# Graph layer: edge-count aggregation, linear attention and a routed feed-forward block

A Trainium2 kernel in raw Bass, and a series of changes to it. Each change is traced through the code, then its result is given.

The kernel runs one graph-network layer on 1250 nodes padded to ten tiles of 128 rows, with hand-placed SBUF buffers and hand-written semaphores. Edges are turned into count matrices in 40 windows of 32 destination rows: VectorE writes one-hot pairs into a ring of 26 slots plus two slots for the remainder, and TensorE multiplies them into one of three PSUM banks. For each window ScalarE copies the bank into `cw0`, VectorE writes the remainder into `cw1`, GpSimd adds both into `acc`, and SP stores both to DRAM, each in three slots. Counting semaphores (`hot_ready`, `hot_used`, `rest_ready`, `rest_used`, `cnt_ready`, `chi_out`, `clo_out`, `acc_step`) order these steps, interleaved with the first matrix products. Weight panels and activations are split into a high and a low part before they are multiplied.

## The inputs

The reference program's inputs, by name, type and shape:

~~~text
x: float32 [1250, 1024]
src: int32 [20000]
dst: int32 [20000]
L0_gnn_W: float32 [1024, 1024]
L0_gnn_b: float32 [1024]
L0_mix_Wq: float32 [1024, 1024]
L0_mix_bq: float32 [1024]
L0_mix_Wk: float32 [1024, 1024]
L0_mix_bk: float32 [1024]
L0_mix_Wv: float32 [1024, 1024]
L0_mix_bv: float32 [1024]
L0_mix_Wo: float32 [1024, 1024]
L0_mix_bo: float32 [1024]
L0_mix_P: float32 [16, 64, 64]
L0_ffn_Wg: float32 [8, 1024, 128]
L0_ffn_Wu: float32 [8, 1024, 128]
L0_ffn_Wd: float32 [8, 128, 1024]
L0_ffn_Wr: float32 [1024, 8]
L0_ffn_temperature: float32 [1]
~~~

## The kernel

This version passes the check below. Parts that the changes do not touch are left out, as marked.

~~~python
from contextlib import ExitStack
import concourse.bass as bass
import numpy as np
from concourse import mybir
F32 = mybir.dt.float32
F32R = mybir.dt.float32r
F16 = mybir.dt.float16
I32 = mybir.dt.int32
ALU = mybir.AluOpType
ACT = mybir.ActivationFunctionType
AX_X = mybir.AxisListType.X
RMAX = bass.bass_isa.ReduceOp.max
P = 128
N = 1250
D = 1024
NT = (N + P - 1) // P
NP = NT * P
NL = NT // 2
KC = D // P
W = D // 2
BANK = 512
HD = 64
E_EDGES = 20000
NCH = (E_EDGES + 4 * P - 1) // (4 * P) * 4
WIN = 32
NWIN = NP // WIN
SRCG = NP // 4
NCHX = NCH + WIN
RING = 26
SHIFT = SRCG - WIN
SHARE = [25, 11, 8, 7, 6, 6, 5, 5, 5, 5] + [4] * 7 + [3] * 22 + [1]
ORDER = list(range(NWIN - 1, -1, -1))
SEEN = [sum(SHARE[w] for w in ORDER[:s]) for s in range(NWIN + 1)]
NEXP = 8
XH = NEXP // 2
EPS = 1e-5
PIECE = 1024
NPIECE = 2 * KC * W // PIECE
EXACT_COUNT = 4096
ZONE_LOW = -1.31100973754
ZONE_HIGH = 1.1e-7
LOGIT_MIN = -80.0
CENTER = 0.36787944117144233
KB = 1024
BASE = 16512
OFF_A = BASE
OFF_B = OFF_A + 80 * KB
OFF_E = OFF_A + 64 * KB
OFF_AF = OFF_B + 64 * KB
OFF_AH = OFF_AF + 8 * KB
OFF_AL = OFF_AH + 8 * KB
OFF_TA = OFF_AL + 8 * KB
OFF_TB = OFF_TA + 8 * KB
OFF_OT = OFF_TB + 8 * KB
OFF_BIAS = OFF_OT + 8 * KB
OFF_STG = OFF_BIAS + 4 * KB
OFF_SM = OFF_STG + 10 * KB
def gps_layer(nc, x, src, dst, wk_nat, wq_nat, pbd, bk_col, bq_col, wv_pan, bv, wh_pan, bh, wo_t, bo,
              wgu_pan, wd_pan, wr_t, temp, out):
    ctx = ExitStack()
    with ctx:
        def at(name, shape, dt, off):
            return nc.alloc_sbuf_tensor_at(name, shape, dt, offset=off)
        def sem(name):
            return ctx.enter_context(nc.semaphore(name))
        def dram(name, shape, dt=F32):
            return nc.dram_tensor(name, shape, dt, kind="Internal").ap()
# ... lines 68 to 77 left out
        panA = [at("panA_hi", [P, 2, KC, W], F32R, OFF_A), at("panA_lo", [P, 2, KC, W], F32R, OFF_A + 32 * KB)]
        panB = [at("panB_hi", [P, 2, KC, W], F32R, OFF_B), at("panB_lo", [P, 2, KC, W], F32R, OFF_B + 32 * KB)]
        hp = [at("hp_hi", [P, NT, D], F32R, OFF_A), at("hp_lo", [P, NT, D], F32R, OFF_A + 40 * KB)]
        actF = at("actF", [P, 2, D], F32, OFF_AF)
# ... lines 82 to 92 left out
        def sm(name, cols, dt=F32, size=4):
            off = small[0]
            small[0] += (cols * size + 31) // 32 * 32
            return at(name, [P, cols], dt, off)
# ... lines 97 to 110 left out
        kvT = at("kvT", [P, 4, P], F32, OFF_TB + 2 * KB)
        w_s = [at(f"w_s{k}", [P, 4, D], F32, (OFF_A, OFF_B)[k // 2] + (16 + 32 * (k % 2)) * KB) for k in range(4)]
        xin = at("xin", [P, 4, D], F32, OFF_AL)
        pbd_s = at("pbd_s", [P, KC, P], F32, OFF_BIAS)
        size = {F32: 4, F32R: 4, I32: 4, F16: 2}
        def lay_out(items, start, stop):
            tensors = []
            for name, shape, dt in items:
                tensors.append(at(name, shape, dt, start))
                start += (int(np.prod(shape[1:])) * size[dt] + 31) // 32 * 32
            assert start <= stop
            return tensors
        srcI, dstI, d5I, d31I, d5F, d31F, srcF, srcG, dmin, cmin, cmax, cin, cx, row4 = lay_out((
            ("srcI", [P, NCH], I32), ("dstI", [P, NCH], I32), ("d5I", [P, NCH], I32), ("d31I", [P, NCH], I32),
            ("d5F", [P, NCH], F32), ("d31F", [P, NCH], F32), ("srcF", [P, NCH], F32), ("srcG", [P, NCH], F32),
            ("dmin", [P, NCH], F32), ("cmin", [P, 2], F32), ("cmax", [P, 2], F32), ("cin", [P, 2, NWIN], F32),
            ("cx", [P, 2, 2, NWIN], F32), ("row4", [1, 3, NWIN], F32)), OFF_AF, OFF_AH)
        qfold = at("qfold", [P, 4, W], F32, OFF_AH)
        (iota, iotaW, key1, key2, id16, idq, shifted, qmask, rowid, chunk, first2, share, rng, bkq, dtmp, fold, lnw,
         rest1, rest2, acc) = lay_out((
            ("iota", [P, SRCG], F16), ("iotaW", [P, NWIN], F32),
            ("key1", [P, NCHX], F32), ("key2", [P, NCHX], F32), ("id16", [P, P], F16), ("idq", [P, 4, P], F16),
            ("shifted", [P, SHIFT + 3 * WIN + SRCG], F16), ("qmask", [P, 4], F32), ("rowid", [P, NT], F32),
            ("chunk", [P, 2, 2], F32), ("first2", [NWIN, 2], F32), ("share", [1, NWIN], F32),
            ("rng", [1, 3, NWIN], I32), ("bkq", [P, 2 * KC], F32),
            ("dtmp", [P, 4, NT], F32), ("fold", [P, 2, W], F32), ("lnw", [P, 2, 20], F32),
            ("rest1", [P, 2, P], F16), ("rest2", [P, 2, SRCG], F16), ("acc", [P, SRCG], F32)), OFF_E, OFF_B)
        hot2e, cw0, cw1 = lay_out((("hot2e", [P, RING // 2, SRCG], F16), ("cw0", [P, 3, SRCG], F32R),
                                   ("cw1", [P, 3, SRCG], F32R)), OFF_B + 16 * KB, OFF_B + 32 * KB)
        hot2o, hot1 = lay_out((
            ("hot2o", [P, RING // 2, SRCG], F16), ("hot1", [P, RING, P], F16)),
            OFF_B + 48 * KB, OFF_B + 64 * KB)
        hot2 = (hot2e, hot2o)
        late = at("late", [P, 4, PIECE], F32, OFF_E)
        route_t = at("route_t", [P, 9, NT * NEXP], F32, OFF_TB + 4 * KB)
        r_inh, r_dist, r_zone, r_w, r_fb, r_c, r_eq, r_rank, r_mask = (route_t[:, k, :] for k in range(9))
        route_s = at("route_s", [P, 2, NT], F32, OFF_TB + 7 * KB)
        r_s, r_none = (route_s[:, k, :] for k in range(2))
        ps = nc.alloc_psum_tensor("ps", [P, 8 * BANK], F32)
        def bank(b, n=BANK):
            return ps[:, b * BANK:b * BANK + n]
        in_x = [sem(f"in_x{k}") for k in range(4)]
        in_fold = sem("in_fold")
        in_edges = sem("in_edges")
        in_small = sem("in_small")
        consts = sem("consts")
        ident_ok = sem("ident_ok")
        fold_mm = sem("fold_mm")
        fold_out = sem("fold_out")
        fold_lo = sem("fold_lo")
# ... lines 161 to 224 left out
        U = {"kv0": 0, "kv1": NT, "q": 2 * NT, "h": 3 * NT, "x": 4 * NT, "gu0": 5 * NT, "gu1": 6 * NT,
             "d": 7 * NT}
        V = {"kv0": 0, "m0": NT, "kv1": NT + 4, "m1": 2 * NT + 4, "q": 2 * NT + 8, "h": 3 * NT + 8,
             "x": 4 * NT + 8, "gu0": 5 * NT + 8, "gu1": 6 * NT + 8, "d": 7 * NT + 8}
        T = {"ln": 0, "q": 2 * NT, "x": 4 * NT, "gu0": 6 * NT, "gu1": 7 * NT}
        FIRST = {"kv0": NPIECE // 2, "kv1": NPIECE // 2}
        JOBS = ("kv0", "kv1", "q", "h", "x", "gu0", "gu1", "d")
        SP_PAIRS = ("x", "gu0")
        POOL_PAIRS = ("kv0", "kv1", "q", "h", "gu1", "d")
        def staged(name, k):
            if name == "x" and k % 4 >= 2:
                return outT[:, k % 4 - 2, :]
            if name == "gu0" and 2 <= k < 6:
                return late[:, k - 2, :]
            return stage[:, k % 2, :]
        def before(name, names=JOBS):
            return sum(NPIECE - FIRST.get(n, 0) for n in names[:names.index(name)]) - FIRST.get(name, 0)
        PANELS = {"kv0": panA, "kv1": panB, "q": panA, "h": panB, "x": panB, "gu0": panB, "gu1": panA,
                  "d": panB}
        LN_STEPS = 10
        X_STEPS = LN_STEPS + 3
        FOLD_BANK = (0, 3)
        CNT = 5
        NFOLD = 4 * KC + 4
        FOLD_START = (0, 0, 0, 5, 10, 15, 20, 26, 31, 36, 36)
        EDGE_CONV = 7
        EDGE_IN = 14 + 4 + 8
        EDGE_PAIR = EDGE_IN + 2
        EDGE_STEPS = EDGE_PAIR + 4
        CONSTS = 13 + 5 + len(set(SHARE))
        def window_bank(s):
            return bank(5 + s % 3, SRCG)
        def stored(s, sems):
            return sems[s % 3], 16 * (s // 3 + 1)
        block = ctx.enter_context(nc.Block())
        def tiles(eng, first=0, last=NL):
            with eng.Fori(first, last) as i:
                for p in range(2):
                    yield 2 * i + p, p, i
        def range_of(eng, row, w, low, high):
            return eng.value_load(rng[0:1, row, w:w + 1], min_val=low, max_val=high)
        def staggered(eng, front, back, extra=None):
            front(0, 0, 0)
            for t, p, i in tiles(eng, 0, NL - 1):
                front(t + 1, 1 - p, i + p)
                back(t, p, i)
                if extra:
                    extra(t, p)
            front(NT - 1, 1, NL - 1)
            back(NT - 2, 0, NL - 1)
            back(NT - 1, 1, NL - 1)
        @block.sync
        def _(sp):
            for s in tr_st:
                sp.sem_inc(s, 16)
            def load_act(source, t, u, p):
                sp.wait_ge(act_lo, u - 1)
                sp.dma_start(actF[:, p, :], source[t]).then_inc(act_in[p], 16)
            def load_bias(parts, v_before):
                if v_before:
                    sp.wait_ge(out_free, v_before + 2)
                n = D // len(parts)
                for k, part in enumerate(parts):
                    sp.dma_start(bias[:, k * n:(k + 1) * n], part.to_broadcast([P, n])).then_inc(bias_in, 16)
            mf = m_d.rearrange("h q k n -> h q (k n)")
            def load_pieces(name, first, second, start, stop, ahead):
# ... lines 291 to 298 left out
            sp.dma_start(wr[:], wr_t).then_inc(in_small, 16)
            sp.dma_start(tmp_t[:, 0:1], temp.to_broadcast([P, 1])).then_inc(in_small, 16)
            for t in range(NT):
                if t + 4 < NT:
# ... lines 303 to 313 left out
            for p in range(2):
                sp.wait_ge(fb_st[p], 16 * 2)
            sp.wait_ge(fold_mm, NFOLD)
            def store_window(s):
                t, k = ORDER[s] // 4, ORDER[s] % 4 * WIN
                for c, done, sems, target in ((cw0, chi_out, chi_st, chi_d), (cw1, clo_out, clo_st, clo_d)):
                    sp.wait_ge(done, s + 1)
                    sp.dma_start(target[t][k:k + WIN, :].rearrange("j (g c) -> g j c", g=4),
                                 c[:, s % 3, :].bitcast(F32)).then_inc(sems[s % 3], 16)
            for hf in range(2):
# ... lines 324 to 328 left out
                if hf == 0:
                    for u in (2, 3):
                        load_act(xnT_d, u, u, u % 2)
                    for s in range(NWIN):
                        u = s // 4 + 3 if s % 4 == 1 else 4
                        if s == 8 or s % 4 == 1 and 5 <= u <= NT + 1:
# ... lines 335 to 380 left out
            def load_counts(t, p):
                sp.dma_start(cHi[:, p].bitcast(F32), chi_d[:, :, bass.ds(t * P, P)].rearrange("c q r -> q c r"))\
                  .then_inc(chi_in[p], 16)
            def load_rest(t):
                sp.dma_start(cLo[:].bitcast(F32), clo_d[:, :, bass.ds(t * P, P)].rearrange("c q r -> q c r"))\
                  .then_inc(clo_in, 16)
# ... lines 387 to 389 left out
            def store_x(t, p):
                sp.wait_ge(c_free, t + 2)
                sp.dma_start(x1_d[t], tokA[:, p, :]).then_inc(x1_st[p], 16)
            def store_x2(t):
                sp.wait_ge(tp_out, 2 * t + T["x"] + 4)
                sp.dma_start(x2T_d[t], outT[:, 1, :]).then_inc(tr_st[1], 16)
# ... lines 396 to 424 left out
                def store_h(t, p):
                    sp.wait_ge(tp_out, t + T[name] + 3)
                    sp.dma_start(hT_d[t][:, hf * W:(hf + 1) * W], outT[:, p, 0:W]).then_inc(tr_st[p], 16)
# ... lines 428 to 444 left out
            for t, p, i in tiles(sp, 0, NL - 1):
                load_act(hT_d, t + 2, t + U["d"] + 2, p)
                sp.wait_ge(out_free, t + V["d"] + 3)
                sp.dma_start(out[t], tokA[:, p, :]).then_inc(o_st[p], 16)
                sp.wait_ge(o_st[p], 16 * i + 16)
                sp.dma_start(tokA[:, p, :], x1_d[t + 2]).then_inc(x1b_in[p], 16)
            for t in (NT - 2, NT - 1):
                sp.wait_ge(out_free, t + V["d"] + 3)
                sp.dma_start(out[t], tokA[:, t % 2, :]).then_inc(o_st[t % 2], 16)
            for p in range(2):
                sp.wait_ge(o_st[p], 16 * NL)
        @block.gpsimd
        def _(pool):
            for m in (ident, id16):
                pool.memset(m[:], 0.0).then_inc(ident_ok, 1)
            for m, value in ((idq, 0.0), (shifted, 0.0), (acc, 0.0), (qmask, 1.0), (key1, -1.0), (key2, -1.0),
                             (cmin, 1000.0), (cmax, -1.0), (ones, 1.0)):
                pool.memset(m[:], value).then_inc(consts, 1)
            pool.wait_ge(ident_ok, 2)
            for m in (ident, id16):
                pool.affine_select(out=m[:], in_=m[:], compare_op=ALU.not_equal, fill=1.0, base=0,
                                   pattern=[[-1, P]], channel_multiplier=1).then_inc(ident_ok, 1)
            pool.wait_ge(consts, 9)
            pool.wait_ge(ident_ok, 4)
            pool.affine_select(out=shifted[:], in_=shifted[:], compare_op=ALU.not_equal, fill=1.0, base=SHIFT,
                               pattern=[[-1, SHIFT + 3 * WIN + SRCG]], channel_multiplier=1).then_inc(consts, 1)
            pool.affine_select(out=qmask[:], in_=qmask[:], compare_op=ALU.is_ge, fill=0.0, base=0,
                               pattern=[[-WIN, 4]], channel_multiplier=1).then_inc(consts, 1)
            pool.wait_ge(consts, 11)
            pool.affine_select(out=qmask[:], in_=qmask[:], compare_op=ALU.is_ge, fill=0.0, base=WIN - 1,
                               pattern=[[WIN, 4]], channel_multiplier=-1).then_inc(consts, 1)
            pool.wait_ge(consts, 12)
            pool.tensor_tensor(idq[:], id16[:].unsqueeze(1).to_broadcast([P, 4, P]),
                               qmask[:].unsqueeze(2).to_broadcast([P, 4, P]), ALU.mult).then_inc(consts, 1)
            for m, pattern, base, channel in ((iota[:], [[1, SRCG]], 0, 0), (iotaW[:], [[1, NWIN]], 0, 0),
                                              (rowid[:], [[P, NT]], 0, 1), (chunk[:, :, 0], [[P, 2]], -1000, 1),
                                              (chunk[:, :, 1], [[P, 2]], 1, 1)):
                pool.iota(m, pattern, base=base, channel_multiplier=channel,
                          allow_small_or_imprecise_dtypes=True).then_inc(consts, 1)
            w = 0
            for n in sorted(set(SHARE), reverse=True):
                pool.memset(share[:, w:w + SHARE.count(n)], float(n)).then_inc(consts, 1)
                w += SHARE.count(n)
            def add_window(s):
                if s:
                    pool.wait_ge(acc_step, 2 * s)
                pool.wait_ge(chi_out, s + 1)
                pool.tensor_tensor(acc[:], acc[:], cw0[:, s % 3, :].bitcast(F32), ALU.add).then_inc(acc_step, 1)
                pool.wait_ge(acc_step, 2 * s + 1)
                pool.wait_ge(clo_out, s + 1)
                pool.tensor_tensor(acc[:], acc[:], cw1[:, s % 3, :].bitcast(F32), ALU.add).then_inc(acc_step, 1)
            def load_pair(name, first, second, after=None):
                n0, k0 = before(name), FIRST.get(name, 0)
                half = NPIECE // 2
                hi, lo = (m[:].rearrange("q a k n -> q (a k n)") for m in PANELS[name])
                def load(k, p):
                    source = first if k < half else second
                    at = k % half * PIECE
                    pool.dma_start(stage[:, p, :], source[:, at:at + PIECE]).then_inc(stg_in[p], 16)
                if n0 + k0:
                    pool.wait_ge(pan_lo, n0 + k0)
                for k in range(k0, k0 + 2):
                    load(k, k % 2)
                for k in range(k0, NPIECE):
                    p = k % 2
                    at = slice(k * PIECE, (k + 1) * PIECE)
                    pool.wait_ge(pan_hi, n0 + k + 1)
                    pool.tensor_tensor(lo[:, at], stage[:, p, :], hi[:, at].bitcast(F32),
                                       ALU.subtract).then_inc(pan_lo, 1)
                    if k + 2 < NPIECE:
                        pool.wait_ge(pan_lo, n0 + k + 1)
                        load(k + 2, p)
                    if after:
                        after(k)
            def split_rest(name):
                n0 = before(name)
                hi, lo = (m[:].rearrange("q a k n -> q (a k n)") for m in PANELS[name])
                for k in range(NPIECE):
                    at = slice(k * PIECE, (k + 1) * PIECE)
                    pool.wait_ge(pan_hi, n0 + k + 1)
                    pool.tensor_tensor(lo[:, at], staged(name, k), hi[:, at].bitcast(F32),
                                       ALU.subtract).then_inc(pan_lo, 1)
            qf = qfold_d.rearrange("h q k n -> h q (k n)")
            for n in range(2 * KC):
                pool.wait_ge(fold_out, n + 1)
                hi, lo = PANELS[f"kv{n // KC}"]
                pool.tensor_tensor(lo[:, 0, n % KC, :], fold[:, n % 2, :], hi[:, 0, n % KC, :].bitcast(F32),
                                   ALU.subtract).then_inc(fold_lo, 1)
            def between_pieces(k):
                add_window(k - FIRST["kv0"])
            load_pair("kv0", None, wv_pan[0], between_pieces)
            for s in range(4, NWIN):
                add_window(s)
            pool.wait_ge(acc_step, 2 * NWIN)
            pool.wait_ge(hot_used, SEEN[NWIN])
            for s in range(NWIN - 3, NWIN):
                pool.wait_ge(*stored(s, chi_st))
                pool.wait_ge(*stored(s, clo_st))
            load_pair("kv1", None, wv_pan[1])
            pool.wait_ge(dg_max, 1)
            pool.partition_all_reduce(degi[:, 1:2], degi[:, 0:1], P, RMAX).then_inc(dg_max, 1)
            pool.wait_ge(out_ready, 2 * V["m0"])
            for k in range(4):
                pool.wait_ge(fold_st[k], 16 * 4)
            load_pair("q", qf[0], qf[1])
# ... lines 550 to 557 left out
        def _(act):
# ... lines 559 to 564 left out
            def load_weights(k):
                act.dma_start(w_s[k][:], (wk_nat, wq_nat)[k // 2][:, k % 2 * 4:k % 2 * 4 + 4, :])\
                   .then_inc(in_w[k], 16)
            act.wait_ge(in_x[0], 16)
            load_weights(0)
            def to_outT(w, bank_no, p, col, k):
                act.wait_ge(tp_ready, w + 1)
                act.wait_ge(tr_st[p], 16 * k + 16)
                act.activation(outT[:, p, col:col + W], bank(6 + bank_no), ACT.Copy).then_inc(tp_out, 1)
            def fold_evac(n):
                act.wait_ge(fold_mm, n + 1)
                source = bank(FOLD_BANK[n % 2])
                if n < 2 * KC:
# ... lines 578 to 600 left out
            def split(u, p, k):
                act.wait_ge(act_in[p], 16 * k + 16)
                act.wait_ge(act_used, u + 1)
                act.activation(actH[:, p, :], actF[:, p, :], ACT.Copy).then_inc(act_hi, 1)
            def split_next(name, t, p, i):
                split(t + U[name] + 1, 1 - p, i + U[name] // 2 + p)
            def piece(name, k, p):
                hi = PANELS[name][0][:].rearrange("q a k n -> q (a k n)")
                if name in SP_PAIRS:
                    act.wait_ge(stg_sp[k], 16 * (SP_PAIRS.index(name) + 1))
                    act.activation(hi[:, k * PIECE:(k + 1) * PIECE], staged(name, k), ACT.Copy).then_inc(pan_hi, 1)
                    return
                n = before(name, POOL_PAIRS)
                act.wait_ge(stg_in[p], 8 * k + 8 * (1 - p) + 8 * n + 8)
                act.activation(hi[:, bass.ds(k * PIECE, PIECE)], stage[:, p, :], ACT.Copy).then_inc(pan_hi, 1)
            def ln1_sqrt(t):
                act.wait_ge(ln_step, LN_STEPS * t if t else LN_STEPS // 2)
                act.activation(lnw[:, t % 2, 15:16], lnw[:, t % 2, 14:15], ACT.Sqrt).then_inc(ln_sqrt, 1)
# ... lines 619 to 625 left out
                    fold_evac(n)
                for h in range(2):
                    to_outT(2 * t + h, h, t % 2, h * W, t // 2)
            for k in range(4):
                act.wait_ge(fold_st[k], 16 * 4)
            split(0, 0, 0)
            split_next("kv0", 0, 0, 0)
            def window(s):
                act.wait_ge(cnt_ready, s + 1)
                if s >= 3:
                    act.wait_ge(*stored(s - 3, chi_st))
                    act.wait_ge(acc_step, 2 * (s - 3) + 1)
                act.activation(cw0[:, s % 3, :], window_bank(s), ACT.Copy).then_inc(chi_out, 1)
            for k in range(FIRST["kv0"], NPIECE):
                piece("kv0", k, k % 2)
                window(k - FIRST["kv0"])
            for s in range(4, 8):
                window(s)
            for hf in range(2):
                name, nxt = (f"kv{hf}", ("kv1", "q")[hf])
                def features(t, p):
                    act.wait_ge(kb_ready, t + hf * NT + 1)
                    act.activation(tokB[:, p, 0:W], tokA[:, p, 0:W], ACT.Relu,
                                   scale=vscale[:, bass.ds(t, 1)]).then_inc(k_ready, 1)
                if hf == 0:
                    for t in range(NT - 1):
                        features(t, t % 2)
                        if t == 0:
                            split(2, 0, 1)
                        for s in range(4 * t + 4, 4 * t + 8) if t else ():
                            window(s)
                            if s % 4 == 0:
                                split(t + 2, t % 2, t // 2 + 1)
# ... lines 659 to 681 left out
                if hf == 0:
                    for k in range(FIRST["kv1"], NPIECE):
                        piece("kv1", k, k % 2)
                    act.wait_ge(dg, 1)
# ... lines 686 to 696 left out
            def q_transposed(t, p, i):
                for h in range(2):
                    to_outT(2 * t + T["q"] + h, h, p, h * W, i + NL)
# ... lines 700 to 702 left out
            def h_hi(t, p):
                act.wait_ge(out_free, t + V["h"] + 3)
                act.activation(hp_hi[:, bass.ds(t * D, D)], tokA[:, p, :], ACT.Copy,
                               scale=dis[:, bass.ds(t, 1)]).then_inc(hhi_ready, 1)
# ... lines 707 to 717 left out
            def x_tile(t, p, i):
                split_next("x", t, p, i)
            def x_transposed(t, p, i):
                act.wait_ge(z_ready, t + 1)
                for h in range(2):
                    to_outT(2 * t + T["x"] + h, h, 1, h * W, t + 2 * NL)
            def x_sqrt(t):
                act.wait_ge(x1s, X_STEPS * t + 1 + 3 + 5)
                act.activation(nrm[:, 1:2], nrm[:, 0:1], ACT.Sqrt).then_inc(x1_sqrt, 1)
# ... lines 727 to 760 left out
                def h_transposed(t, p, i):
                    to_outT(t + T[name], p, p, 0, i + (2 + hf) * NL + p * NT)
# ... lines 763 to 774 left out
        def _(dve):
# ... lines 776 to 778 left out
            def split(u, p, k):
                dve.wait_ge(act_in[p], 16 * k + 16)
                dve.wait_ge(act_hi, u + 1)
                dve.tensor_tensor(actL[:, p, :], actF[:, p, :], actH[:, p, :].bitcast(F32), ALU.subtract)\
                   .then_inc(act_lo, 1)
            def split_next(name, t, p, i):
                split(t + U[name] + 1, 1 - p, i + U[name] // 2 + p)
            def refine(value, y, t, out_y, step, s):
                dve.tensor_tensor(t, y, y, ALU.mult).then_inc(step, 1)
                dve.wait_ge(step, s + 1)
                dve.tensor_tensor(t, t, value, ALU.mult).then_inc(step, 1)
                dve.wait_ge(step, s + 2)
                dve.tensor_scalar(t, t, -0.5, 1.5, ALU.mult, ALU.add).then_inc(step, 1)
                dve.wait_ge(step, s + 3)
                dve.tensor_tensor(out_y, y, t, ALU.mult).then_inc(step, 1)
                dve.wait_ge(step, s + 4)
            def layernorm(xin, target, step, s, root, n, done, before_second=None):
# ... lines 796 to 807 left out
                refine(nrm[:, 0:1], nrm[:, 2:3], nrm[:, 3:4], nrm[:, 4:5], step, s + 6)
                dve.tensor_scalar(target, xin, mv[:, 0:1], nrm[:, 4:5], ALU.subtract, ALU.mult).then_inc(done, 1)
            es = [0]
            def edge(ins):
                ins.then_inc(edge_step, 1)
                es[0] += 1
                dve.wait_ge(edge_step, es[0])
# ... lines 815 to 833 left out
            def ln1(t):
                if t + 1 < NT:
                    ln1_stats(t + 1)
                ln1_normalise(t)
# ... lines 838 to 843 left out
            edge(dve.tensor_copy(d5F[:], d5I[:]))
            edge(dve.tensor_scalar(dmin[:], d5F[:], 0.0, 1000.0, ALU.is_lt, ALU.mult))
            edge(dve.tensor_tensor(dmin[:], dmin[:], d5F[:], ALU.add))
            edge(dve.tensor_scalar(d31I[:], dstI[:], WIN - 1, None, ALU.bitwise_and))
            edge(dve.tensor_copy(d31F[:], d31I[:]))
            assert es[0] == EDGE_CONV
            dve.wait_ge(consts, CONSTS)
            edge(dve.tensor_scalar(vscale[:], rowid[:], float(N), 1.0 / HD ** 0.5, ALU.is_lt, ALU.mult))
            edge(dve.tensor_scalar(srcG[:], srcF[:], float(SRCG), None, ALU.is_ge))
            for g in (2, 3):
                edge(dve.scalar_tensor_tensor(out=srcG[:], in0=srcF[:], scalar=float(g * SRCG), in1=srcG[:],
                                              op0=ALU.is_ge, op1=ALU.add))
            edge(dve.scalar_tensor_tensor(out=key2[:, 0:NCH], in0=srcG[:], scalar=-float(SRCG), in1=srcF[:],
                                          op0=ALU.mult, op1=ALU.add))
            edge(dve.scalar_tensor_tensor(out=key1[:, 0:NCH], in0=srcG[:], scalar=float(WIN), in1=d31F[:],
                                          op0=ALU.mult, op1=ALU.add))
            edge(dve.scalar_tensor_tensor(out=key1[:, 0:NCH], in0=d5F[:], scalar=512.0, in1=key1[:, 0:NCH],
                                          op0=ALU.mult, op1=ALU.add))
            ln1(4)
            ln1(5)
# ... lines 864 to 867 left out
            for a in range(2):
                edge(dve.tensor_scalar(cin[:, a, :], iotaW[:], cmin[:, a:a + 1], None, ALU.is_ge))
                edge(dve.scalar_tensor_tensor(out=cin[:, a, :], in0=iotaW[:], scalar=cmax[:, a:a + 1],
                                              in1=cin[:, a, :], op0=ALU.is_le, op1=ALU.mult))
                for j in range(2):
                    edge(dve.tensor_scalar(cx[:, a, j, :], cin[:, a, :], chunk[:, a, j:j + 1], None, ALU.mult))
            assert es[0] == EDGE_IN
            ln1(6)
            dve.wait_ge(range_mm, 2)
            edge(dve.tensor_reduce(first2[:, 0:1], bank(2)[0:NWIN, 0:2 * P], AX_X, ALU.min))
            edge(dve.tensor_reduce(first2[:, 1:2], bank(2)[0:NWIN, 2 * P:4 * P], AX_X, ALU.max))
            assert es[0] == EDGE_PAIR
            ln1(7)
            dve.wait_ge(range_mm, 3)
            edge(dve.tensor_scalar(row4[:, 0, :], bank(4)[0:1, 0:NWIN], 1000.0, float(NCH - 1), ALU.add, ALU.min))
            edge(dve.tensor_tensor(row4[:, 1, :], row4[:, 0, :], share[:], ALU.add))
            edge(dve.scalar_tensor_tensor(out=row4[:, 2, :], in0=row4[:, 1, :], scalar=1.0,
                                          in1=bank(4)[0:1, NWIN:2 * NWIN], op0=ALU.add, op1=ALU.max))
            edge(dve.tensor_copy(rng[:], row4[:]))
            assert es[0] == EDGE_STEPS
# ... lines 888 to 895 left out
            def hot_pair(target1, target2, w, column, ready):
                dve.tensor_scalar(target1, iota[:, 0:P], key1[:, column], -512.0 * w, ALU.subtract, ALU.is_equal)
                dve.tensor_scalar(target2, iota[:], key2[:, column], None, ALU.is_equal).then_inc(ready, 1)
            made = [0]
            firsts = {}
            def one_hots(upto):
                while made[0] < upto:
                    n = made[0]
                    s = max(k for k in range(NWIN) if SEEN[k] <= n)
                    w = ORDER[s]
                    if n == SEEN[s]:
                        firsts[s] = range_of(dve, 0, w, 0, NCH - 1)
                    if n >= RING:
                        dve.wait_ge(hot_used, n - RING + 1)
                    hot_pair(hot1[:, n % RING, :], hot2[n % 2][:, n % RING // 2, :], w,
                             bass.ds(firsts[s] + (n - SEEN[s]), 1), hot_ready)
                    made[0] += 1
            def rest(s):
                w, p = ORDER[s], s % 2
                start = range_of(dve, 1, w, 1, NCHX - 2)
                stop = range_of(dve, 2, w, 2, NCHX - 1)
                with dve.Fori(start, stop) as j:
                    n = dve.snap(rests[p])
                    dve.wait_ge(rest_used[p], n + 1)
                    hot_pair(rest1[:, p, :], rest2[:, p, :], w, bass.ds(j, 1), rest_ready[p])
                    dve.reg_add(rests[p], rests[p], 1)
            def window_lo(s):
                dve.wait_ge(chi_out, s + 1)
                if s >= 3:
                    dve.wait_ge(*stored(s - 3, clo_st))
                    dve.wait_ge(acc_step, 2 * (s - 3) + 2)
                dve.tensor_tensor(cw1[:, s % 3, :], window_bank(s), cw0[:, s % 3, :].bitcast(F32), ALU.subtract)\
                   .then_inc(clo_out, 1)
            def window_step(s):
                if s:
                    window_lo(s - 1)
                if s + 1 < NWIN:
                    one_hots(SEEN[s + 2])
                    rest(s + 1)
                    one_hots(min(SEEN[max(s, 1) - 1] + RING, SEEN[NWIN]))
            dve.memset(kvT[:], 0.0).then_inc(kvT_step, 1)
            dve.wait_ge(fold_mm, NFOLD)
            one_hots(RING)
            rest(0)
            for hf in range(2):
                name = f"kv{hf}"
                dve.wait_ge(bias_in, 32 * (hf + 1))
                if hf:
                    for p in range(2):
                        dve.wait_ge(m_st[p], 32)
                def kv_tile(t, p, i, split_too=True):
                    if split_too:
                        split_next(name, t, p, i)
                    dve.wait_ge(kv_used, t + hf * NT + 1)
                    dve.wait_ge(out_ready, 2 * t + 2 * V[name] + 1)
                    dve.tensor_tensor(tokA[:, p, 0:W], bank(2 * p), bias[:, 0:W], ALU.add).then_inc(kb_ready, 1)
                    dve.wait_ge(out_ready, 2 * t + 2 * V[name] + 2)
                    dve.tensor_tensor(tokA[:, p, W:D], bank(2 * p + 1), bias[:, W:D], ALU.add)\
                       .then_inc(out_free, 1)
                if hf == 0:
                    for s in range(7):
                        window_step(s)
                    kv_tile(0, 0, 0, split_too=False)
                    split(2, 0, 1)
                    window_step(7)
                    for t in range(1, NT - 1):
                        kv_tile(t, t % 2, t // 2, split_too=False)
                        for s in range(4 * t + 4, 4 * t + 8):
                            window_step(s)
                            if s % 4 == 0:
                                split(t + 2, t % 2, t // 2 + 1)
                    window_lo(NWIN - 1)
                    kv_tile(NT - 1, 1, NL - 1, split_too=False)
                else:
                    kv_tile(0, 0, 0, split_too=False)
                    kv_tile(1, 1, 0)
                    for t, p, i in tiles(dve, 1, NL):
                        kv_tile(t, p, i)
                dve.wait_ge(kv_used, (hf + 1) * NT + 2)
                for k in range(2):
                    own = slice(k * HD, (k + 1) * HD)
                    dve.tensor_copy(kvT[own, :, own], bank(4).rearrange("q (g m) -> q g m", g=4)[own, :, own])\
                       .then_inc(kvT_step, 1)
# ... lines 979 to 1011 left out
            def h_lo(t, p):
                dve.wait_ge(hhi_ready, t + 1)
                dve.scalar_tensor_tensor(out=hp_lo[:, bass.ds(t * D, D)], in0=tokA[:, p, :],
                                         scalar=dis[:, bass.ds(t, 1)],
                                         in1=hp_hi[:, bass.ds(t * D, D)].bitcast(F32),
                                         op0=ALU.mult, op1=ALU.subtract).then_inc(hlo_ready, 1)
            for t, p, i in tiles(dve, 0, NL - 1):
                h_bias(t, p, i)
# ... lines 1020 to 1026 left out
            def x_tile(t, p, i, between=None, split_too=True):
# ... lines 1028 to 1041 left out
                dve.scalar_tensor_tensor(out=xt[:, 0:W], in0=bank(4), scalar=dis[:, bass.ds(t, 1)],
                                         in1=xt[:, 0:W], op0=ALU.mult, op1=ALU.add).then_inc(x1s, 1)
                dve.wait_ge(out_free, v + 3)
                dve.wait_ge(c_ready, 2 * t + 2)
                dve.scalar_tensor_tensor(out=xt[:, W:D], in0=bank(5), scalar=dis[:, bass.ds(t, 1)],
                                         in1=xt[:, W:D], op0=ALU.mult, op1=ALU.add).then_inc(c_free, 1)
                dve.wait_ge(x1s, s + 3)
                def second_half():
                    dve.wait_ge(c_free, t + 2)
                    dve.wait_ge(tp_ready, 2 * t + T["x"])
                layernorm(xt, tokB[:, 0, :], x1s, s + 3, x1_sqrt, t + 1, x2_ready, second_half)
            def logits(t):
                dve.wait_ge(z_ready, t + 2)
                dve.tensor_scalar(zlog[:, bass.ds(NEXP * t, NEXP)], bank(7, NEXP), tmp_t[:, 1:2], None,
                                  ALU.mult).then_inc(z_read, 1)
            dve.wait_ge(in_small, 32)
            dve.reciprocal(tmp_t[:, 1:2], tmp_t[:, 0:1]).then_inc(x1s, 1)
# ... lines 1059 to 1064 left out
            def before_last():
                logits(NT - 3)
                split_next("gu0", 0, 0, 0)
# ... lines 1068 to 1071 left out
            def route(ins):
                ins.then_inc(rt, 1)
                rs[0] += 1
                dve.wait_ge(rt, rs[0])
            def by_tile(m):
                return m.rearrange("q (t e) -> q t e", e=NEXP)
            def spread(m):
                return m.unsqueeze(2).to_broadcast([P, NT, NEXP])
# ... lines 1080 to 1111 left out
            def normalise(m):
                route(dve.tensor_reduce(r_s, by_tile(m), AX_X, ALU.add))
                route(dve.tensor_scalar(r_s, r_s, 1e-8, None, ALU.max))
                route(dve.reciprocal(r_s, r_s))
                route(dve.tensor_tensor(by_tile(m), by_tile(m), spread(r_s), ALU.mult))
# ... lines 1117 to 1157 left out
        def _(pe):
# ... lines 1159 to 1164 left out
            def chunk_windows():
                pe.wait_ge(edge_step, 5)
                for a, m in enumerate((d5F, dmin)):
                    pe.transpose(bank(1)[:, 2 * a * P:2 * a * P + P], m[:, 0:P], ident[:])
                    mm = pe.transpose(bank(1)[0:NCH - P, 2 * a * P + P:2 * a * P + 2 * P], m[:, P:NCH], ident[:])
                mm.then_inc(range_mm, 1)
# ... lines 1171 to 1183 left out
            def transposes(source, b):
                for k in range(4):
                    last = pe.transpose(bank(6 + b)[:, k * P:(k + 1) * P], source[:, k * P:(k + 1) * P], ident[:])
                last.then_inc(tp_ready, 1)
            def fold(n):
# ... lines 1189 to 1195 left out
                for g in range(4):
# ... lines 1197 to 1202 left out
                    mm = pe.matmul(target[0:1 if biases else P, g * P:(g + 1) * P], left, right, start=True,
                                   stop=True)
                mm.then_inc(fold_mm, 1)
            for t in range(NT):
                if t == 2:
# ... lines 1208 to 1217 left out
            for p in range(2):
                pe.reg_mov(rests[p], 0)
            def window(s):
                w, p, target = ORDER[s], s % 2, window_bank(s)
                if s == 0:
                    pe.wait_ge(consts, CONSTS)
                if s >= 3:
                    pe.wait_ge(chi_out, s - 2)
                    pe.wait_ge(clo_out, s - 2)
                for n in range(SEEN[s], SEEN[s + 1]):
                    pe.wait_ge(hot_ready, n + 1)
                    pe.matmul(target, hot1[:, n % RING, :], hot2[n % 2][:, n % RING // 2, :],
                              start=(n == SEEN[s]), stop=False).then_inc(hot_used, 1)
                start = range_of(pe, 1, w, 1, NCHX - 2)
                stop = range_of(pe, 2, w, 2, NCHX - 1)
                with pe.Fori(start, stop):
                    n = pe.snap(rests[p])
                    pe.wait_ge(rest_ready[p], n + 1)
                    pe.matmul(target, rest1[:, p, :], rest2[:, p, :], start=False, stop=False)\
                      .then_inc(rest_used[p], 1)
                    pe.reg_add(rests[p], rests[p], 1)
                g, col = w // 10, SHIFT + w // 10 * WIN - w % 10 * WIN
                pe.matmul(target, idq[:, g, :], shifted[:, col:col + SRCG], start=False, stop=True)\
                  .then_inc(cnt_ready, 1)
# ... lines 1242 to 1261 left out
            def panels(name):
                pe.wait_ge(pan_lo, before(name) + NPIECE)
                pe.wait_ge(pan_hi, before(name) + NPIECE)
# ... lines 1265 to 1289 left out
            for hf in range(2):
# ... lines 1291 to 1327 left out
                if hf == 0:
                    pe.wait_ge(acc_step, 2 * NWIN)
                    for c in range(NT):
                        g, col = c * P // SRCG, c * P % SRCG
# ... lines 1332 to 1339 left out
            def q_transposes(t, p, i):
                for h in range(2):
                    pe.wait_ge(q_relu, 4 + 2 * t + h + 1)
                    pe.wait_ge(tp_out, 2 * t + T["q"] + h + 1)
                    transposes(tokB[:, p, h * W:(h + 1) * W], h)
# ... lines 1345 to 1399 left out
                def h_transposes(t, p, i):
                    pe.wait_ge(out_free, t + V[name] + 3)
                    pe.wait_ge(tp_out, t + T[name] + 1)
                    transposes(tokB[:, p, 0:W], p)
# ... lines 1404 to 1416 left out
def _panels(w, np):
    return w.reshape(KC, P, 2, W).transpose(2, 1, 0, 3).reshape(2, P, KC * W)
def _layouts(np, x, src, dst, L0_gnn_W, L0_gnn_b, L0_mix_Wq, L0_mix_bq, L0_mix_Wk, L0_mix_bk, L0_mix_Wv, L0_mix_bv,
             L0_mix_Wo, L0_mix_bo, L0_mix_P, L0_ffn_Wg, L0_ffn_Wu, L0_ffn_Wd, L0_ffn_Wr, L0_ffn_temperature):
    def rows(w):
        return w.reshape(KC, P, -1).transpose(1, 0, 2)
    def edges(e):
        full = np.full(NCH * P, -1, dtype=e.dtype)
        full[:E_EDGES] = e
        return full.reshape(NCH, P).T
# ... lines 1427 to 1439 left out
def kernel(**inputs):
# ... lines 1441 to 1445 left out
    for k, a in enumerate(_layouts(np, **{name: np.asarray(a) for name, a in inputs.items()})):
        a = np.ascontiguousarray(a)
        arrays[f"in_{k}"] = a
        args.append(nc.dram_tensor(f"in_{k}", a.shape, mybir.dt.from_np(a.dtype), kind="ExternalInput").ap())
    args.append(nc.dram_tensor("out", (NT, P, D), F32, kind="ExternalOutput").ap())
# ... lines 1451 to 1454 left out
~~~

## The check

Each version is built for the chip and then run in the instruction-level simulator with its race detector on. The run must end, and the outputs must be finite and agree with the reference within bounds. A version can fail by a data race (a PSUM bank conflict among them), a semaphore race, a deadlock, NaN or inf, wrong values, a read of memory that it has not written, or a refusal by the build. The simulator fills memory that was never written with NaN and refuses most reads of bytes that still belong to an earlier tile.

## Change 1, to the kernel above

This one passes the check and is taken as given; some later changes start from it.

~~~diff
--- before.py
+++ after.py
@@ -934,7 +934,6 @@
                     rest(s + 1)
                     one_hots(min(SEEN[max(s, 1) - 1] + RING, SEEN[NWIN]))
             dve.memset(kvT[:], 0.0).then_inc(kvT_step, 1)
-            dve.wait_ge(fold_mm, NFOLD)
             one_hots(RING)
             rest(0)
             for hf in range(2):
@@ -953,11 +952,10 @@
                     dve.tensor_tensor(tokA[:, p, W:D], bank(2 * p + 1), bias[:, W:D], ALU.add)\
                        .then_inc(out_free, 1)
                 if hf == 0:
-                    for s in range(7):
+                    for s in range(8):
                         window_step(s)
                     kv_tile(0, 0, 0, split_too=False)
                     split(2, 0, 1)
-                    window_step(7)
                     for t in range(1, NT - 1):
                         kv_tile(t, t % 2, t // 2, split_too=False)
                         for s in range(4 * t + 4, 4 * t + 8):
~~~

## Change 2, on top of change 1

~~~diff
--- before.py
+++ after.py
@@ -934,6 +934,7 @@
                     rest(s + 1)
                     one_hots(min(SEEN[max(s, 1) - 1] + RING, SEEN[NWIN]))
             dve.memset(kvT[:], 0.0).then_inc(kvT_step, 1)
+            dve.wait_ge(fold_mm, NFOLD)
             one_hots(RING)
             rest(0)
             for hf in range(2):
@@ -956,6 +957,7 @@
                         window_step(s)
                     kv_tile(0, 0, 0, split_too=False)
                     split(2, 0, 1)
+                    window_step(7)
                     for t in range(1, NT - 1):
                         kv_tile(t, t % 2, t // 2, split_too=False)
                         for s in range(4 * t + 4, 4 * t + 8):
~~~

The change puts back VectorE's wait on `fold_mm` before `one_hots(RING)` and adds a `window_step(7)` call after `split(2, 0, 1)`, with the loop over `range(8)` kept. Two things are to be checked: whether `clo_out` counts each window exactly once through `window_lo`, and whether each pair that `rest(8)` makes is matched by one matmul of `window(8)` that frees its `rest_used` slot.

The loop over `range(8)` already runs `window_step(7)`. Its `window_lo(6)` writes `cw1[:, 0, :]` and raises `clo_out` to 7. GpSimd's `add_window(6)` waits for that 7 and reads `cw1[:, 0, :]` in its second add, which brings `acc_step` to 14. The added `window_step(7)` begins with `window_lo(6)` again and writes the same slot. Its waits ask for `chi_out` 7, the `clo_st` store of window 3, and `acc_step` at 2 * 3 + 2 = 8. An `acc_step` of 8 shows that `add_window(3)` is done; the read that has to be over is the one that brings 14. The second write is therefore unordered against GpSimd's read, and it also posts `clo_out` 8 before `window_lo(7)` has run.

The repeated call also runs `rest(8)` twice, at least one pair each time, because `row4[:, 2, :]` is at least `row4[:, 1, :]` plus 1. `window(8)` walks the range once, so a surplus pair stays in slot 0 for `window(10)`. That second fault stands behind `window_lo(6)` in the same step, so the race on `cw1` is met first.

Verdict: it fails with a data race.

Result: the version failed with a data race.

~~~text
RaceCondition: Single-core race (core 0)
WRITE(cw1_123) without proper synchronization with prior op READ(cw1_123) which is Pool instruction #74, but this WRITE is only synchronized with Pool instructions through #69.
Prior Instruction I-990 :  PL TensorTensor wait:S[clo_out]>=7 out=[dt.float32@acc_120_set:[[320, 128], [1, 320]]] in=[dt.float32@acc_120_set:[[320, 128], [1, 320]], dt.float32@cw1_123_set:[[960, 128], [1, 320]]] op=AluOpType.add  update:S[acc_step]++1
Current Instruction I-3808 : DVE TensorTensor wait:S[acc_step]>=8 out=[dt.float32r@cw1_123_set:[[960, 128], [1, 320]]] in=[dt.float32@ps_set+2560:[[4096, 128], [1, 320]], dt.float32@cw0_122_set:[[960, 128], [1, 320]]] op=AluOpType.subtract  update:S[clo_out]++1
~~~

## Change 3, on top of change 1

~~~diff
--- before.py
+++ after.py
@@ -531,7 +531,8 @@
                 pool.tensor_tensor(lo[:, 0, n % KC, :], fold[:, n % 2, :], hi[:, 0, n % KC, :].bitcast(F32),
                                    ALU.subtract).then_inc(fold_lo, 1)
             def between_pieces(k):
-                add_window(k - FIRST["kv0"])
+                if k % 2:
+                    add_window((k - FIRST["kv0"]) // 2)
             load_pair("kv0", None, wv_pan[0], between_pieces)
             for s in range(4, NWIN):
                 add_window(s)
@@ -638,7 +639,8 @@
                 act.activation(cw0[:, s % 3, :], window_bank(s), ACT.Copy).then_inc(chi_out, 1)
             for k in range(FIRST["kv0"], NPIECE):
                 piece("kv0", k, k % 2)
-                window(k - FIRST["kv0"])
+                if k % 2:
+                    window((k - FIRST["kv0"]) // 2)
             for s in range(4, 8):
                 window(s)
             for hf in range(2):
@@ -934,6 +936,7 @@
                     rest(s + 1)
                     one_hots(min(SEEN[max(s, 1) - 1] + RING, SEEN[NWIN]))
             dve.memset(kvT[:], 0.0).then_inc(kvT_step, 1)
+            dve.wait_ge(fold_mm, NFOLD)
             one_hots(RING)
             rest(0)
             for hf in range(2):
~~~

The change restores VectorE's `fold_mm` wait and makes GpSimd's `add_window` and ScalarE's `window` run only on odd pieces of `kv0`, with the index halved. Two things are to be checked: whether `add_window` runs once for every window in order, so that `acc_step` reaches each awaited `2 * s`, and whether ScalarE's `window` calls cover every index, so that `chi_out` matches the windows copied.

`NPIECE` is 8 and `FIRST["kv0"]` is 4, so `k` runs 4 to 7. The odd values 5 and 7 give `add_window(0)` and `add_window(1)`, and the next loop starts at `s` = 4. Each call adds 2, so `acc_step` is 4 when `add_window(4)` executes `pool.wait_ge(acc_step, 2 * s)` and asks for 8. The missing four belong to windows 2 and 3, which GpSimd now skips, so it waits on its own count.

ScalarE likewise copies windows 0 and 1, leaves `chi_out` at 2, and goes on to `window(4)`, which waits for `cnt_ready` 5. TensorE closes windows 0 to 3, so `cnt_ready` is 4. In `window(4)` its bank is free, since `chi_out` and `clo_out` are both 2, but the remainder matmul needs a pair of `rest(4)` in slot 0. VectorE makes that pair in `window_step(3)`, behind `window_lo(2)`, which waits for `chi_out` 3. ScalarE would post 3 only with the copy in `window(4)`. ScalarE waits for TensorE, TensorE for VectorE, VectorE for ScalarE.

Verdict: it deadlocks.

Result: the version deadlocked.

~~~text
DeadlockException: Deadlock detected!
simulate(): machine quiescent with 8 timeline(s) still parked — deadlock:
  Core 0: ACT waits for PE, PE waits for DVE, DVE waits for ACT.
  The program has branches, so an instruction said to be still to come may never run.
  Core 0: ACT is stuck at I-1640 (EventSemaphore, just before kernel.py:639): cnt_ready (Sem137) is 4 and must be >= 5. PE I-8517 (Matmult, kernel.py:1241) would add 1, but comes 3 instructions after I-8513, where PE is stuck; 35 more instructions would add to it.
  Core 0: PE is stuck at I-8513 (Matmult, kernel.py:1237): rest_ready0 (Sem133) is 2 and must be >= 3. DVE I-3401 (TensorScalarPtr, kernel.py:900) would add 1, but comes 13 instructions after I-3367, where DVE is stuck; 17 more instructions would add to it.
[cut]
~~~

## Change 4, on top of change 1

~~~diff
--- before.py
+++ after.py
@@ -638,7 +638,8 @@
                 act.activation(cw0[:, s % 3, :], window_bank(s), ACT.Copy).then_inc(chi_out, 1)
             for k in range(FIRST["kv0"], NPIECE):
                 piece("kv0", k, k % 2)
-                window(k - FIRST["kv0"])
+                if k % 2:
+                    window((k - FIRST["kv0"]) // 2)
             for s in range(4, 8):
                 window(s)
             for hf in range(2):
@@ -934,6 +935,7 @@
                     rest(s + 1)
                     one_hots(min(SEEN[max(s, 1) - 1] + RING, SEEN[NWIN]))
             dve.memset(kvT[:], 0.0).then_inc(kvT_step, 1)
+            dve.wait_ge(fold_mm, NFOLD)
             one_hots(RING)
             rest(0)
             for hf in range(2):
~~~

The change restores VectorE's `fold_mm` wait and makes ScalarE call `window` only on odd pieces of `kv0`, with the index halved, while GpSimd's `between_pieces` stays as it was. Two things are to be checked: whether ScalarE's `window` calls cover every window index once, and whether `chi_out` at `s + 1` means that `cw0[:, s % 3, :]` holds window `s` when `add_window(s)` reads it.

`kv0` has pieces `k` = 4 to 7. ScalarE calls `window` at 5 and 7, with indices 0 and 1, and the next loop begins with `window(4)`; windows 2 and 3 are never copied. `chi_out` stands at 2 while `window(4)` waits for `cnt_ready` 5. TensorE has closed windows 0 to 3, giving `cnt_ready` 4. Its `window(4)` finds `chi_out` and `clo_out` at the required 2, then waits on `rest_ready` of slot 0 for a pair of `rest(4)`. That pair belongs to `window_step(3)` on VectorE, which opens with `window_lo(2)` and waits for `chi_out` 3. The third increment is the one in ScalarE's `window(4)`, so the three engines wait in a circle.

GpSimd still calls `add_window(0)` to `add_window(3)`, one per piece. The first two find `chi_out` 1 and 2; `add_window(2)`, after piece 6, parks on 3. Had `window(4)` posted that 3, `add_window(2)` would have read `cw0[:, 2, :]` while the copy lay in `cw0[:, 1, :]`, since 4 % 3 is 1. The circle closes before this second fault can act.

Verdict: it deadlocks.

Result: the version deadlocked.

~~~text
DeadlockException: Deadlock detected!
simulate(): machine quiescent with 9 timeline(s) still parked — deadlock:
  Core 0: DVE waits for ACT, ACT waits for PE, PE waits for DVE.
  The program has branches, so an instruction said to be still to come may never run.
  Core 0: DVE is stuck at I-3379 (TensorTensor, kernel.py:928): chi_out (Sem140) is 2 and must be >= 3. ACT I-1653 (Activation, kernel.py:638) would add 1, but comes 1 instruction after I-1652, where ACT is stuck; 35 more instructions would add to it.
  Core 0: ACT is stuck at I-1652 (EventSemaphore, just before kernel.py:638): cnt_ready (Sem137) is 4 and must be >= 5. PE I-8529 (Matmult, kernel.py:1240) would add 1, but comes 3 instructions after I-8525, where PE is stuck; 35 more instructions would add to it.
[cut]
~~~

## Change 5, to the kernel above

~~~diff
--- before.py
+++ after.py
@@ -29,7 +29,7 @@
 RING = 26
 SHIFT = SRCG - WIN
 SHARE = [25, 11, 8, 7, 6, 6, 5, 5, 5, 5] + [4] * 7 + [3] * 22 + [1]
-ORDER = list(range(NWIN - 1, -1, -1))
+ORDER = list(range(NWIN))
 SEEN = [sum(SHARE[w] for w in ORDER[:s]) for s in range(NWIN + 1)]
 NEXP = 8
 XH = NEXP // 2
~~~

The change makes `ORDER` ascending, so the windows are processed from 0 upward and the largest entries of `SHARE` come first. Two things are to be checked: whether every `hot_used` wait in `one_hots(SEEN[s + 2])` can be met by matmuls already free to issue with `RING` slots, and whether `share`, `rng` and `store_window` address each window by its number rather than by its place in the sequence.

`SEEN` now starts 0, 25, 36, 44, 51. `one_hots(RING)` makes 26 pairs, so all 25 of window 0 exist before `window_step(0)`. That step makes pairs 26 to 35, which wait for `hot_used` 1 to 10; these are the first ten matmuls of `window(0)`, whose `hot_ready` waits are already met. For `s` of 1 or more the step begins with `window_lo(s - 1)`, which waits for `chi_out` at `s`. ScalarE posts it after `cnt_ready` reaches `s`, set by the closing matmul of `window(s - 1)`. Matmuls complete in program order by the Trainium skill's TensorE page, so `hot_used` is then at least `SEEN[s]`. `one_hots(SEEN[s + 2])` needs at most `SEEN[s + 2]` - 26, and two neighbouring shares from index 1 on sum to at most 11 + 8 = 19. The wait is already met, and the `one_hots` call that ends the step asks for at most `SEEN[s - 1]`.

`SHARE` descends, and the memsets of `share` lay its values out from 25 downwards, so column `w` holds `SHARE[w]`. `rng` is read at `w = ORDER[s]`, and `store_window` takes tile and row from `ORDER[s]`. The slots `s % 3` and `s % 2` follow the sequence, on every engine alike.

Verdict: it passes the check.

Result: the version passed the check.

## Change 6, on top of change 5

~~~diff
--- before.py
+++ after.py
@@ -957,7 +957,6 @@
                         window_step(s)
                     kv_tile(0, 0, 0, split_too=False)
                     split(2, 0, 1)
-                    window_step(7)
                     for t in range(1, NT - 1):
                         kv_tile(t, t % 2, t // 2, split_too=False)
                         for s in range(4 * t + 4, 4 * t + 8):
~~~

The change removes the `window_step(7)` call that stood between `split(2, 0, 1)` and the tile loop, leaving the loop over `range(7)` and the later steps as they are. Two things are to be checked: whether `window_lo(6)` still runs, so that `clo_out` and `cw1` cover every window, and whether the pairs of `rest(8)` are still made for the `rest_ready` waits in `window(8)`.

The loop over `range(7)` runs `window_lo(0)` to `window_lo(5)`, so `clo_out` is 6. The next step is `window_step(8)`, whose `window_lo(7)` makes it 7. `window_lo(6)` is run by neither. GpSimd's `add_window(6)` accepts that 7 and reads `cw1[:, 0, :]`, which still holds window 3. That sum is wrong, but no wait stops on it; `add_window(7)` then parks on 8.

`rest(8)` was made in `window_step(7)`. Slot 0 has received the pairs of `rest(0)`, `rest(2)`, `rest(4)` and `rest(6)`, all consumed by windows of the same numbers. `window(8)` has at least one remainder trip, because `row4[:, 2, :]` exceeds `row4[:, 1, :]`, so TensorE waits for one more `rest_ready` in slot 0. The next such pair is `rest(10)`, in `window_step(9)`. Before it VectorE runs `split(t + 2, ...)` with `t` = 1, which waits for `act_hi` 4. ScalarE posts that in its `split` after `window(8)`, and `window(8)` waits for `cnt_ready` 9, the closing matmul TensorE has not reached. TensorE, VectorE and ScalarE wait on one another.

Verdict: it deadlocks.

Result: the version deadlocked.

~~~text
DeadlockException: Deadlock detected!
simulate(): machine quiescent with 9 timeline(s) still parked — deadlock:
  Core 0: PE waits for DVE, DVE waits for ACT, ACT waits for PE.
  The program has branches, so an instruction said to be still to come may never run.
  Core 0: PE is stuck at I-8821 (Matmult, kernel.py:1235): rest_ready0 (Sem133) is 4 and must be >= 5. DVE I-4408 (TensorScalarPtr, kernel.py:898) would add 1, but comes 15 instructions after I-4370, where DVE is stuck; 14 more instructions would add to it.
  Core 0: DVE is stuck at I-4370 (TensorTensor, kernel.py:782): act_hi (Sem153) is 3 and must be >= 4. ACT I-1685 (Activation, kernel.py:604) would add 1, but comes 3 instructions after I-1681, where ACT is stuck; 36 more instructions would add to it.
[cut]
~~~

## Change 7, on top of change 1

~~~diff
--- before.py
+++ after.py
@@ -127,18 +127,18 @@
             ("cx", [P, 2, 2, NWIN], F32), ("row4", [1, 3, NWIN], F32)), OFF_AF, OFF_AH)
         qfold = at("qfold", [P, 4, W], F32, OFF_AH)
         (iota, iotaW, key1, key2, id16, idq, shifted, qmask, rowid, chunk, first2, share, rng, bkq, dtmp, fold, lnw,
-         rest1, rest2, acc) = lay_out((
+         rest1, rest2) = lay_out((
             ("iota", [P, SRCG], F16), ("iotaW", [P, NWIN], F32),
             ("key1", [P, NCHX], F32), ("key2", [P, NCHX], F32), ("id16", [P, P], F16), ("idq", [P, 4, P], F16),
             ("shifted", [P, SHIFT + 3 * WIN + SRCG], F16), ("qmask", [P, 4], F32), ("rowid", [P, NT], F32),
             ("chunk", [P, 2, 2], F32), ("first2", [NWIN, 2], F32), ("share", [1, NWIN], F32),
             ("rng", [1, 3, NWIN], I32), ("bkq", [P, 2 * KC], F32),
             ("dtmp", [P, 4, NT], F32), ("fold", [P, 2, W], F32), ("lnw", [P, 2, 20], F32),
-            ("rest1", [P, 2, P], F16), ("rest2", [P, 2, SRCG], F16), ("acc", [P, SRCG], F32)), OFF_E, OFF_B)
+            ("rest1", [P, 2, P], F16), ("rest2", [P, 2, SRCG], F16)), OFF_E, OFF_B)
         hot2e, cw0, cw1 = lay_out((("hot2e", [P, RING // 2, SRCG], F16), ("cw0", [P, 3, SRCG], F32R),
                                    ("cw1", [P, 3, SRCG], F32R)), OFF_B + 16 * KB, OFF_B + 32 * KB)
-        hot2o, hot1 = lay_out((
-            ("hot2o", [P, RING // 2, SRCG], F16), ("hot1", [P, RING, P], F16)),
+        hot2o, hot1, acc = lay_out((
+            ("hot2o", [P, RING // 2, SRCG], F16), ("hot1", [P, RING, P], F16), ("acc", [P, SRCG], F32)),
             OFF_B + 48 * KB, OFF_B + 64 * KB)
         hot2 = (hot2e, hot2o)
         late = at("late", [P, 4, PIECE], F32, OFF_E)
@@ -531,7 +531,8 @@
                 pool.tensor_tensor(lo[:, 0, n % KC, :], fold[:, n % 2, :], hi[:, 0, n % KC, :].bitcast(F32),
                                    ALU.subtract).then_inc(fold_lo, 1)
             def between_pieces(k):
-                add_window(k - FIRST["kv0"])
+                if k % 2:
+                    add_window((k - FIRST["kv0"]) // 2)
             load_pair("kv0", None, wv_pan[0], between_pieces)
             for s in range(4, NWIN):
                 add_window(s)
@@ -638,7 +639,8 @@
                 act.activation(cw0[:, s % 3, :], window_bank(s), ACT.Copy).then_inc(chi_out, 1)
             for k in range(FIRST["kv0"], NPIECE):
                 piece("kv0", k, k % 2)
-                window(k - FIRST["kv0"])
+                if k % 2:
+                    window((k - FIRST["kv0"]) // 2)
             for s in range(4, 8):
                 window(s)
             for hf in range(2):
@@ -934,6 +936,7 @@
                     rest(s + 1)
                     one_hots(min(SEEN[max(s, 1) - 1] + RING, SEEN[NWIN]))
             dve.memset(kvT[:], 0.0).then_inc(kvT_step, 1)
+            dve.wait_ge(fold_mm, NFOLD)
             one_hots(RING)
             rest(0)
             for hf in range(2):
~~~

The change moves `acc` behind `hot1`, restores the `fold_mm` wait, and runs `add_window` and ScalarE's `window` on odd `kv0` pieces with a halved index. Two things are to be checked: whether the zeros set in `acc` survive until `add_window(0)`, given the bytes of `w_s[3]`, and whether the halved calls and later loops together cover every window once.

`hot2o` takes 13 * 320 * 2 = 8320 bytes and `hot1` 26 * 128 * 2 = 6656, so `acc` starts 14976 bytes past `OFF_B + 48 * KB` and ends at 16256. `w_s[3]` starts at the same offset and is 4 * 1024 * 4 = 16384 bytes long, so all of `acc` lies inside it. GpSimd zeroes `acc` in its opening list of memsets. ScalarE's queue starts the weight loads only after `act.wait_ge(in_x[0], 16)`, and `load_weights` fills `w_s[k][:]` whole. The load puts weights over the zeros; the opposite order would put zeros into weights. The restored `fold_mm` wait orders VectorE's later one-hot writes and leaves the memset where it was. `add_window(0)` then reads `acc[:]` from bytes that belong to `w_s[3]`. On a chip the sum would start from weights.

The halved index gives windows 0 and 1 at pieces 5 and 7, and the later loops start at 4. With windows 2 and 3 missing, `add_window(4)` would wait for `acc_step` 8 with only 4 posted. `add_window(0)` comes at piece 5, so the read of `acc` is met first.

Verdict: it reads memory that it has not written, or goes out of bounds.

Result: the version read memory that it had not written, or went out of bounds.

~~~text
RuntimeError: Attempt to read data for sbuf tensor acc_125 (id: 82) accessed memory that's potentially conflicting with
  - w_s3_83 (line 63, 
~~~
